# A change to a kernel

A Trainium2 kernel in raw Bass. Each change is traced through the code before it is run; then its result is given, and at the end why.

## The inputs

From the reference program:

~~~python
kernel_name = 'mk_audio_tower_d2_tok_audfeat512_r4_27d2d0'
~~~

The reference program's inputs, by name, type and shape:

~~~text
x: float32 [64, 375, 2]
L0_tok_W: float32 [256, 128]
L0_tok_b: float32 [128]
L0_tok_gamma: float32 [128]
L0_tok_beta: float32 [128]
L0_attn_proxy: float32 [16, 128]
L0_ffn_W_q: float32 [128, 1024]
L0_ffn_keys: float32 [8, 64, 2, 64]
L0_ffn_down_embed: float32 [16384, 128]
L0_ffn_up_embed: float32 [16384, 128]
L1_attn_We1: float32 [512, 128]
L1_attn_be1: float32 [512]
L1_attn_We2: float32 [128, 512]
L1_attn_be2: float32 [128]
L1_attn_Wk1: float32 [512, 128]
L1_attn_bk1: float32 [512]
L1_attn_Wk2: float32 [256, 512]
L1_attn_bk2: float32 [256]
L1_ffn_gate_w: float32 [128, 8]
L1_ffn_gate_b: float32 [8]
L1_ffn_w1: float32 [8, 128, 256]
L1_ffn_b1: float32 [8, 256]
L1_ffn_w2: float32 [8, 256, 128]
L1_ffn_b2: float32 [8, 128]
~~~

## The kernel

This version passes the check below. Parts that the changes do not touch are left out, as marked.

~~~python
from contextlib import ExitStack
import concourse.bass as bass
from concourse import mybir
F32 = mybir.dt.float32
ALU = mybir.AluOpType
ACT = mybir.ActivationFunctionType
AX = mybir.AxisListType
D = 128
CLIPS, PATCHES = 64, 4
BLOCK = 128
TILES = CLIPS * PATCHES // 128
PROXIES = 16
HEADS, KEYS, DKEY, TOPK = 8, 64, 64, 16
GROUPS, GHEADS = 2, 4
WEIGHED = ((0, 4), (4, 6), (6, 8))
HIDDEN = 512
CH = HIDDEN // 128
EXPERTS, FCH = 8, 2
NORMS = 5
TOK_EPS, LN_EPS = 1e-3, 1e-5
REMOVED = -3.4028234663852886e38
TAKEN = 3.0e38
RECTS = [(i, max(i, 1), TOPK // (i + 1)) for i in (0, 1, 2, 4, 8)]
PAIRS = sum(ni * nj for _, ni, nj in RECTS)
FIRST = dict(w=2 * D, tok_b=D)
CONST = dict(ident=128, gamma=D, beta=D, causal=128, proxy=PROXIES)
LATER = dict(clip=128, down=PAIRS, be1=CH, bk1=CH, bk2=2, b1=EXPERTS * FCH, gate=EXPERTS)
ROWS = dict(up=D, b2=D, be2=D, gate_b=EXPERTS)
MLPW = dict(we1=HIDDEN, wk1=HIDDEN, we2=CH * D, wk2=CH * 2 * D)
def columns(pack):
    at, out = 0, {}
# ... lines 32 to 35 left out
def build(nc, patches_in, first_in, const_in, later_in, rows_in, keyw_in, mlpw_in, w1_in, w2_in, out):
    with ExitStack() as ctx:
        def sb(name, shape):
            return ctx.enter_context(nc.sbuf_tensor(name, shape, F32))
        def bank(name):
            return ctx.enter_context(nc.psum_tensor(name, [128, 512], F32))
        def sem(name):
            return ctx.enter_context(nc.semaphore(name))
# ... lines 44 to 61 left out
        causal, proxy_t = const[:, CC["causal"]], const[:, CC["proxy"]]
# ... lines 63 to 70 left out
        keymat = sb("keymat", [128, HEADS, 2, KEYS])
        stats = sb("stats", [128, TILES, NORMS, 6])
# ... lines 73 to 78 left out
        xt = sb("xt", [128, TILES, 4, 128])
# ... lines 80 to 83 left out
        prods_t = sb("prods_t", [PROXIES, TILES, 128])
        mix_t = sb("mix_t", [PROXIES, TILES, 128])
        att_t = sb("att_t", [128, TILES, 128])
        scores = sb("scores", [128, TILES, HEADS, 2, KEYS])
# ... lines 88 to 116 left out
        hid = sb("hid", [128, TILES, EXPERTS, FCH, 128])
        acc = sb("acc", [128, TILES, EXPERTS + 1, D])
        busy = ctx.enter_context(nc.sbuf_tensor("busy", [128, 256], mybir.dt.bfloat16))
        chain = [bank(f"chain{t}") for t in range(TILES)]
        wide = [bank(f"wide{i}") for i in range(6)]
        patches_s = [sem(f"patches_in{t}") for t in range(TILES)]
        keyw_s = [sem(f"keyw_in{b}") for b in range(2)]
        first_in_s, const_s, later_s, rows_s, mlpw_s, w1_s, w2_s, stored = (
            sem(n) for n in ("first_in", "const_in", "later_in", "rows_in", "mlpw_in",
                             "w1_in", "w2_in", "stored"))
        consts_set, proxy_q_ready, busy_set = sem("consts_set"), sem("proxy_q_ready"), sem("busy_set")
        keymat_done, keymat_ready = sem("keymat_done"), sem("keymat_ready")
        stats_ready, var_ready, lnvar_ready, rstd_ready, h_ready, xn_ready, xt_done, xt_ready = (
            each(n) for n in ("stats_ready", "var_ready", "lnvar_ready", "rstd_ready", "h_ready",
                              "xn_ready", "xt_done", "xt_ready"))
# ... lines 132 to 156 left out
            "gate_left_ready", "gate_exp_ready", "gate_w_ready", "gate_sum", "gate_inv",
            "gate_t_done", "gate_t_ready", "b2_done", "hid_done", "expert_done",
            "gate_raw_ready", "b2_ready"))
        hid_ready = [sem(f"hid_ready{n}") for n in ("_even", "_odd")]
        acc_ready = each("acc_ready")
        score_bank = [[wide[0], wide[1]], [wide[2], wide[3]]]
        fold_bank = [wide[2], wide[3]]
        down_bank = wide[4]
        mlp_bank = [(wide[4], chain[t], wide[5]) for t in range(TILES)]
        hid_bank = [wide[0:2], wide[0:2] + wide[4:6]]
        expert_bank = wide[2:4]
        block = ctx.enter_context(nc.Block())
        @block.sync
        def _(sp):
# ... lines 171 to 207 left out
            def divide(t, n):
                hs = slice(*WEIGHED[n])
                pool.wait_ge(inv16_ready, len(WEIGHED) * t + n + 1)
                pool.tensor_tensor(
                    share[:, t, hs, :], chosen[:, t, hs, :],
                    inv16[:, t, hs].unsqueeze(2).to_broadcast([128, hs.stop - hs.start, PAIRS]),
                    ALU.mult).then_inc(share_ready[n], 1)
# ... lines 215 to 220 left out
        def _(pe):
            def stay_warm(n, bank=wide[5]):
                for _ in range(n):
                    nc.tensor.matmul(bank[:, 0:256], busy[:, 0:128], busy[:, :],
                                     start=True, stop=True)
# ... lines 226 to 244 left out
            def turn_x(t, n):
                pe.wait_ge(xn_ready[t], n + 1)
                nc.tensor.transpose(chain[t][:, 128:256], xn[:, t, n, :], ident)\
                    .then_inc(xt_done[t], 1)
            def proxy_products(t):
                pe.wait_ge(xt_ready[t], 1)
                if t == 0:
                    pe.wait_ge(proxy_q_ready, 1)
                nc.tensor.matmul(chain[t][:, 256:256 + PROXIES], xt[:, t, 0, :], proxy_q[:, :],
                                 start=True, stop=True)
                nc.tensor.matmul(chain[t][0:PROXIES, 384:512], proxy_t, xt[:, t, 0, :],
                                 start=True, stop=True).then_inc(prods_done, 1)
            def turn_mix(t):
                pe.wait_ge(mix_ready, t + 1)
                nc.tensor.transpose(chain[t][0:PROXIES, 0:128], mix[:, t, :], ident)\
                    .then_inc(mix_t_done, 1)
            def proxy_attention(t):
                pe.wait_ge(prods_t_ready, t + 1)
                pe.wait_ge(mix_t_ready, t + 1)
                nc.tensor.matmul(chain[t][:, 128:256], prods_t[:, t, :], mix_t[:, t, :],
                                 start=True, stop=True).then_inc(att_done, 1)
            def proxy_output(t):
                pe.wait_ge(att_ready, t + 1)
                nc.tensor.matmul(chain[t][:, 256:384], att_t[:, t, :], xn[:, t, 0, :],
                                 start=True, stop=True).then_inc(att_out, 1)
            def key_scores(t):
                pe.wait_ge(xt_ready[t], 2)
                for b in range(2):
                    if t == 0:
                        pe.wait_ge(keymat_ready, b + 1)
                    nc.tensor.matmul(
                        score_bank[t][b][:, :], xt[:, t, 1, :],
                        keymat[:, b * GHEADS:(b + 1) * GHEADS, :, :].rearrange("f h a k -> f (h a k)"),
                        start=True, stop=True).then_inc(scores_done, 1)
                if t == 0:
                    pe.wait_ge(later_s, 16)
                nc.tensor.matmul(down_bank[0:PAIRS, t * 128:(t + 1) * 128], later[:, LC["down"]],
                                 xt[:, t, 1, :], start=True, stop=True).then_inc(down_done, 1)
            def sum_heads(t, n):
                h0, h1 = WEIGHED[n]
# ... lines 285 to 290 left out
            def expert_up(t):
                pe.wait_ge(expert_t_ready, t + 1)
                if t == 0:
                    pe.wait_ge(rows_s, 16)
                nc.tensor.matmul(chain[t][:, 256:384], expert_t[:, t, :], rows[0:PAIRS, RC["up"]],
                                 start=True, stop=True).then_inc(up_done, 1)
# ... lines 297 to 329 left out
            def turn_clip(t):
                pe.wait_ge(clip_ready, t + 1)
                nc.tensor.transpose(chain[t][:, 128:256], clip_p[:, t, :], ident)\
                    .then_inc(clip_t_done, 1)
            def clip_output(t):
                pe.wait_ge(clip_t_ready, t + 1)
                pe.wait_ge(embs_ready, t + 1)
                nc.tensor.matmul(chain[t][:, 256:384], clip_t[:, t, :], embs[:, t, :],
                                 start=True, stop=True).then_inc(clip_out, 1)
            def gate_logits(t):
                pe.wait_ge(xt_ready[t], 4)
                nc.tensor.matmul(chain[t][:, 0:EXPERTS], ones[0:1, :], rows[0:1, RC["gate_b"]],
                                 start=True, stop=False)
                nc.tensor.matmul(chain[t][:, 0:EXPERTS], xt[:, t, 3, :], later[:, LC["gate"]],
                                 start=False, stop=True).then_inc(gate_done, 1)
            def expert_hidden(t, e):
                banks = hid_bank[t]
                if t == 0 and e == 0:
                    pe.wait_ge(w1_s, 16)
                if e >= len(banks):
                    pe.wait_ge(hid_ready[e % 2], EXPERTS // 2 * t + (e - len(banks)) // 2 + 1)
                for f in range(FCH):
                    last = nc.tensor.matmul(banks[e % len(banks)][:, f * 128:(f + 1) * 128],
                                            w1[:, e, f, :], xt[:, t, 3, :], start=True, stop=True)
                last.then_inc(hid_done, 1)
            def expert_output(t, e):
                if t == 0 and e == 0:
                    pe.wait_ge(w2_s, 16)
                if e >= 2:
                    pe.wait_ge(acc_ready[t], e - 1)
                elif t == 1:
                    pe.wait_ge(acc_ready[0], EXPERTS - 1 + e)
                pe.wait_ge(hid_ready[e % 2], EXPERTS // 2 * t + e // 2 + 1)
                for f in range(FCH):
                    last = nc.tensor.matmul(expert_bank[e % 2][:, 0:D], hid[:, t, e, f, :],
                                            w2[:, e, f, :], start=(f == 0), stop=(f == FCH - 1))
                last.then_inc(expert_done, 1)
            def turn_gate(t):
                pe.wait_ge(gate_w_ready, t + 1)
                nc.tensor.transpose(chain[t][0:EXPERTS, 0:128], gate_w[:, t, :], ident)\
                    .then_inc(gate_t_done, 1)
            def gate_bias(t):
                pe.wait_ge(gate_t_ready, t + 1)
                nc.tensor.matmul(chain[t][:, 384:512], gate_t[:, t, :], rows[0:EXPERTS, RC["b2"]],
                                 start=True, stop=True).then_inc(b2_done, 1)
            pe.wait_ge(busy_set, 1)
            stay_warm(14)
            project(0)
            stay_warm(2)
            project(1)
            stay_warm(8)
            pe.wait_ge(const_s, 16)
            fold_keys(0, 4)
            turn_x(0, 0)
            stay_warm(3)
            proxy_products(0)
            stay_warm(2)
            turn_x(1, 0)
            stay_warm(2)
            turn_mix(0)
            proxy_products(1)
            stay_warm(1)
            proxy_attention(0)
            stay_warm(5)
            proxy_output(0)
            turn_mix(1)
            fold_keys(4, 2)
            proxy_attention(1)
            fold_keys(6, 2)
            proxy_output(1)
            turn_x(0, 1)
            stay_warm(2)
            key_scores(0)
            turn_x(1, 1)
            stay_warm(2)
            key_scores(1)
            pe.wait_ge(gelu_ready, TILES)
            pe.wait_ge(left8_ready, 2)
            stay_warm(14, wide[3])
            sum_heads(0, 0)
            sum_heads(0, 1)
# ... lines 411 to 429 left out
            expert_hidden(0, 0)
            sum_heads(1, 0)
            expert_hidden(0, 1)
            expert_output(0, 0)
            sum_heads(1, 1)
            sum_heads(1, 2)
            expert_hidden(0, 2)
            expert_output(0, 1)
            expert_hidden(0, 3)
            expert_up(1)
            turn_gate(0)
            expert_output(0, 2)
            expert_hidden(0, 4)
            gate_bias(0)
            expert_output(0, 3)
            turn_x(1, 2)
            expert_hidden(0, 5)
            mlp_hidden(1)
            expert_output(0, 4)
            keys_queries(1)
            expert_hidden(0, 6)
            clip_logits(1)
            values(1)
            expert_output(0, 5)
            expert_hidden(0, 7)
            turn_clip(1)
            expert_output(0, 6)
            clip_output(1)
            expert_output(0, 7)
            stay_warm(10, wide[5])
            turn_x(1, 3)
            stay_warm(2, wide[5])
            gate_logits(1)
            for e in range(3):
                expert_hidden(1, e)
            for e in range(EXPERTS):
                if e + 3 < EXPERTS:
                    expert_hidden(1, e + 3)
                expert_output(1, e)
                if e == 1:
                    turn_gate(1)
                if e == 2:
                    gate_bias(1)
        @block.scalar
        def _(act):
            act.dma_start(patches[:, 0, :, :], patches_in[:, 0, :, :]).then_inc(patches_s[0], 16)
            act.dma_start(const[:, :], const_in).then_inc(const_s, 16)
            nc.scalar.preload_act_table_set("natural_log_exp_and_others")
            def inverse_std(t, n):
                act.wait_ge(var_ready[t], n + 1)
                e = 0 if n == 0 else 1
# ... lines 481 to 485 left out
            def keep_xt(t, n):
                act.wait_ge(xt_done[t], n + 1)
                nc.scalar.activation(xt[:, t, n, :], chain[t][:, 128:256], ACT.Copy)\
                    .then_inc(xt_ready[t], 1)
            def proxy_softmax(t):
                act.wait_ge(prod_max, t + 1)
                act.wait_ge(prods_t_ready, t + 1)
                nc.scalar.activation(mix[:, t, :], chain[t][:, 256:256 + PROXIES], ACT.Exp,
                                     bias=negmax[:, t, 0:1], accum_out=total[:, t, 0:1])\
                    .then_inc(mix_ready, 1)
            def keep_keymat(b):
                act.wait_ge(keymat_done, GHEADS * (b + 1))
                nc.scalar.activation(
                    keymat[:, b * GHEADS:(b + 1) * GHEADS, :, :].rearrange("f h a k -> f (h a k)"),
                    fold_bank[b][:, :], ACT.Copy).then_inc(keymat_ready, 1)
            def keep_scores(t, b):
                act.wait_ge(scores_done, 2 * t + b + 1)
                for q in range(2):
                    hs = b * GHEADS + 2 * q
                    nc.scalar.activation(
                        scores[:, t, hs:hs + 2, :, :].rearrange("p h a k -> p (h a k)"),
                        score_bank[t][b][:, q * 256:(q + 1) * 256], ACT.Copy)\
                        .then_inc(scores_ready, 1)
            def expert_gelu(t):
                act.wait_ge(down_done, TILES)
                nc.scalar.activation(gelu[:, t, :], down_bank[0:PAIRS, t * 128:(t + 1) * 128],
                                     ACT.Gelu).then_inc(gelu_ready, 1)
            def pair_exp(t, g):
                act.wait_ge(shifted_ready, GROUPS * t + g + 1)
                hs = slice(g * GHEADS, (g + 1) * GHEADS)
                nc.scalar.activation(expo[:, t, hs, :], shifted[:, t, hs, :], ACT.Exp)\
                    .then_inc(expo_ready, 1)
            def mlp_relu(t, i):
                to, bias = ((hk, bk1), (he, be1))[i // 2]
                act.wait_ge(mlp_done[i], t + 1)
                for c, u in enumerate(((0, 1), (2, 3), (0, 1, 2, 3))[i]):
                    nc.scalar.activation(to[:, t, u, :], mlp_bank[t][i][:, c * 128:(c + 1) * 128],
                                         ACT.Relu, bias=bias[:, u:u + 1]).then_inc(mlp_ready[i], 1)
            def keep_keys(t):
                act.wait_ge(key_done, t + 1)
                nc.scalar.activation(kq[:, t, 0, :], mlp_bank[t][0][:, 0:128], ACT.Identity,
                                     bias=bk2[:, 0:1]).then_inc(key_ready, 1)
            def keep_queries(t):
                act.wait_ge(query_done, t + 1)
                nc.scalar.activation(kq[:, t, 1, :], mlp_bank[t][1][:, 0:128], ACT.Identity,
                                     bias=bk2[:, 1:2]).then_inc(query_ready, 1)
            def keep_embs(t):
                act.wait_ge(embs_done, t + 1)
                nc.scalar.activation(embs[:, t, :], mlp_bank[t][2][:, 0:D], ACT.Copy)\
                    .then_inc(embs_ready, 1)
            def clip_softmax(t):
                act.wait_ge(logit_max, t + 1)
                nc.scalar.activation(clip_p[:, t, :], logits[:, t, :], ACT.Exp,
                                     bias=negmax[:, t, 1:2], accum_out=total[:, t, 1:2])\
                    .then_inc(clip_ready, 1)
            def keep_clip_t(t):
                act.wait_ge(clip_t_done, t + 1)
                nc.scalar.activation(clip_t[:, t, :], chain[t][:, 128:256], ACT.Copy)\
                    .then_inc(clip_t_ready, 1)
            def gate_softmax(t):
                act.wait_ge(gate_neg_ready, t + 1)
                nc.scalar.activation(gate_exp[:, t, :], gate[:, t, 0:EXPERTS], ACT.Exp,
                                     bias=gate_neg[:, t:t + 1]).then_inc(gate_exp_ready, 1)
            def keep_gate_t(t):
                act.wait_ge(gate_t_done, t + 1)
                nc.scalar.activation(gate_t[:, t, :], chain[t][0:EXPERTS, 0:128], ACT.Copy)\
                    .then_inc(gate_t_ready, 1)
            def expert_relu(t, e):
                act.wait_ge(hid_done, EXPERTS * t + e + 1)
                banks = hid_bank[t]
                for f in range(FCH):
                    unit = e * FCH + f
                    last = nc.scalar.activation(
                        hid[:, t, e, f, :], banks[e % len(banks)][:, f * 128:(f + 1) * 128],
                        ACT.Relu, bias=b1[:, unit:unit + 1])
                last.then_inc(hid_ready[0], 1)
            act.wait_ge(const_s, 16)
            nc.scalar.activation(proxy_q[:, :], proxy_t, ACT.Copy, scale=PROXIES ** -0.5)\
                .then_inc(proxy_q_ready, 1)
            act.wait_ge(consts_set, 3)
            inverse_std(0, 0)
            inverse_std(0, 1)
# ... lines 568 to 574 left out
            inverse_std(0, 2)
            keep_keymat(1)
            keep_xt(0, 1)
            keep_scores(0, 0)
            keep_scores(0, 1)
            inverse_std(1, 2)
            keep_xt(1, 1)
            keep_scores(1, 0)
            keep_scores(1, 1)
            for t in range(TILES):
                expert_gelu(t)
            nc.scalar.preload_act_table_set("natural_log_exp_and_others")
            act.wait_ge(later_s, 16)
            pair_exp(0, 0)
            pair_exp(0, 1)
            inverse_std(0, 3)
# ... lines 591 to 593 left out
            keep_keys(0)
            keep_queries(0)
            pair_exp(1, 0)
            clip_softmax(0)
            keep_embs(0)
            keep_clip_t(0)
            inverse_std(0, 4)
            pair_exp(1, 1)
            keep_xt(0, 3)
            gate_softmax(0)
            expert_relu(0, 0)
            expert_relu(0, 2)
            inverse_std(1, 3)
            keep_gate_t(0)
            expert_relu(0, 4)
            keep_xt(1, 2)
            mlp_relu(1, 0)
            mlp_relu(1, 2)
            keep_keys(1)
            keep_queries(1)
            expert_relu(0, 6)
            clip_softmax(1)
            keep_embs(1)
            keep_clip_t(1)
            inverse_std(1, 4)
            keep_xt(1, 3)
            expert_relu(1, 0)
            gate_softmax(1)
            expert_relu(1, 2)
            keep_gate_t(1)
            expert_relu(1, 4)
            expert_relu(1, 6)
        @block.vector
        def _(dve):
            dve.memset(busy[:, :], 1.0).then_inc(busy_set, 1)
            def moments(t, n, src):
                nc.vector.bn_stats(stats[:, t, n, :], src).then_inc(stats_ready[t], 1)
                dve.wait_ge(stats_ready[t], n + 1)
                nc.vector.bn_aggr(mv[:, t, n, :], stats[:, t, n, :]).then_inc(var_ready[t], 1)
            def normalize(t, n):
                dve.wait_ge(rstd_ready[t], n + 1)
                nc.vector.tensor_scalar(xn[:, t, n - 1, :], h[:, t, n - 1, :], mv[:, t, n, 0:1],
                                        rstd[:, t, n:n + 1], ALU.subtract, ALU.mult)\
                    .then_inc(xn_ready[t], 1)
# ... lines 638 to 647 left out
            def token_out(t):
                dve.wait_ge(centred_ready, t + 1)
                dve.wait_ge(rstd_ready[t], 1)
                nc.vector.scalar_tensor_tensor(h[:, t, 0, :], centred[:, t, :], rstd[:, t, 0:1],
                                               beta, ALU.mult, ALU.add).then_inc(h_ready[t], 1)
            def h_moments(t, n):
                dve.wait_ge(h_ready[t], n)
                moments(t, n, h[:, t, n - 1, :])
            def proxy_max(t):
                dve.wait_ge(prods_done, t + 1)
                nc.vector.tensor_reduce(negmax[:, t, 0:1], chain[t][:, 256:256 + PROXIES],
                                        axis=AX.X, op=ALU.max, negate=True).then_inc(prod_max, 1)
                nc.vector.tensor_copy(prods_t[:, t, :], chain[t][0:PROXIES, 384:512])\
                    .then_inc(prods_t_ready, 1)
            def keep_mix_t(t):
                dve.wait_ge(mix_t_done, t + 1)
# ... lines 664 to 676 left out
            def best_keys(t, hd):
# ... lines 678 to 681 left out
                for a in range(2):
                    dve.wait_ge(best8, 2 * HEADS * t + 2 * hd + a + 1)
                    nc.vector.match_replace(rest[:, t, hd, a, :], best[:, t, hd, a, 0:8],
                                            scores[:, t, hd, a, :], REMOVED).then_inc(rest_ready, 1)
                for a in range(2):
                    dve.wait_ge(rest_ready, 2 * HEADS * t + 2 * hd + a + 1)
                    nc.vector.max(best[:, t, hd, a, 8:16], rest[:, t, hd, a, :]).then_inc(best16, 1)
            def best_pairs(t, h0):
                two = (h0, h0 + 1)
                dve.wait_ge(pairs_ready, len(RECTS) * (GROUPS * t + h0 // GHEADS + 1))
                for hd in two:
                    nc.vector.max(pair_top[:, t, hd, 0:8], pairs[:, t, hd, :]).then_inc(pair8, 1)
                for hd in two:
                    dve.wait_ge(pair8, HEADS * t + hd + 1)
                    nc.vector.match_replace(left8[:, t, hd, :], pair_top[:, t, hd, 0:8],
                                            pairs[:, t, hd, :], REMOVED).then_inc(left8_ready, 1)
                for hd in two:
                    dve.wait_ge(left8_ready, HEADS * t + hd + 1)
                    nc.vector.max(pair_top[:, t, hd, 8:16], left8[:, t, hd, :]).then_inc(pair16, 1)
                for hd in two:
                    dve.wait_ge(pair16, HEADS * t + hd + 1)
                    nc.vector.match_replace(left16[:, t, hd, :], pair_top[:, t, hd, 8:16],
                                            left8[:, t, hd, :], REMOVED).then_inc(left16_ready, 1)
            def pair_weights(t, n):
                h0, h1 = WEIGHED[n]
                hs, at = slice(h0, h1), len(WEIGHED) * t + n + 1
                dve.wait_ge(left16_ready, HEADS * t + h1)
                dve.wait_ge(expo_ready, GROUPS * t + (h1 - 1) // GHEADS + 1)
                nc.vector.scalar_tensor_tensor(chosen[:, t, hs, :], left16[:, t, hs, :], REMOVED,
                                               expo[:, t, hs, :], ALU.is_equal, ALU.mult)\
                    .then_inc(chosen_ready, 1)
                dve.wait_ge(chosen_ready, at)
                nc.vector.tensor_reduce(norm16[:, t, hs], chosen[:, t, hs, :], axis=AX.X, op=ALU.add)\
                    .then_inc(norm16_ready, 1)
                dve.wait_ge(norm16_ready, at)
                nc.vector.reciprocal(inv16[:, t, hs], norm16[:, t, hs]).then_inc(inv16_ready, 1)
            def divide(t, n):
                hs = slice(*WEIGHED[n])
                dve.wait_ge(inv16_ready, len(WEIGHED) * t + n + 1)
                nc.vector.tensor_tensor(
                    share[:, t, hs, :], chosen[:, t, hs, :],
                    inv16[:, t, hs].unsqueeze(2).to_broadcast([128, hs.stop - hs.start, PAIRS]),
                    ALU.mult).then_inc(share_ready[n], 1)
            def expert_mix(t):
                dve.wait_ge(expert_w_done, t + 1)
                if t == 0:
                    dve.wait_ge(gelu_ready, TILES)
                nc.vector.tensor_tensor(expert_t[:, t, :], chain[t][0:PAIRS, 0:128], gelu[:, t, :],
                                        ALU.mult).then_inc(expert_t_ready, 1)
            def add_experts(t):
                dve.wait_ge(up_done, t + 1)
                nc.vector.tensor_tensor(h[:, t, 2, :], chain[t][:, 256:384], h[:, t, 1, :], ALU.add)\
                    .then_inc(h_ready[t], 1)
                h_moments(t, 3)
            def mlp_relu():
                dve.wait_ge(mlp_done[1], 2)
                for c, u in enumerate((2, 3)):
                    nc.vector.tensor_scalar(hk[:, 1, u, :], mlp_bank[1][1][:, c * 128:(c + 1) * 128],
                                            bk1[:, u:u + 1], 0.0, ALU.add, ALU.max)\
                        .then_inc(mlp_ready[1], 1)
            def clip_max(t):
                dve.wait_ge(logits_done, t + 1)
                nc.vector.tensor_tensor(logits[:, t, :], chain[t][:, 0:128], other_clip, ALU.add)\
                    .then_inc(logits_ready, 1)
                dve.wait_ge(logits_ready, t + 1)
                nc.vector.tensor_reduce(negmax[:, t, 1:2], logits[:, t, :], axis=AX.X, op=ALU.max,
                                        negate=True).then_inc(logit_max, 1)
            def add_clip(t):
                dve.wait_ge(clip_ready, t + 1)
                nc.vector.reciprocal(inv[:, t, 1:2], total[:, t, 1:2]).then_inc(clip_inv, 1)
                dve.wait_ge(clip_out, t + 1)
                dve.wait_ge(clip_inv, t + 1)
                nc.vector.scalar_tensor_tensor(h[:, t, 3, :], chain[t][:, 256:384], inv[:, t, 1:2],
                                               h[:, t, 2, :], ALU.mult, ALU.add)\
                    .then_inc(h_ready[t], 1)
                h_moments(t, 4)
            def gate_sort(t):
                dve.wait_ge(gate_done, t + 1)
                nc.vector.tensor_copy(gate[:, t, 0:EXPERTS], chain[t][:, 0:EXPERTS])\
# ... lines 761 to 784 left out
            def expert_relu(t, e):
# ... lines 786 to 789 left out
                    last = nc.vector.tensor_scalar(
                        hid[:, t, e, f, :], banks[e % len(banks)][:, f * 128:(f + 1) * 128],
                        b1[:, unit:unit + 1], 0.0, ALU.add, ALU.max)
                last.then_inc(hid_ready[1], 1)
            def add_expert(t, e):
                dve.wait_ge(expert_done, EXPERTS * t + e + 1)
                before = acc[:, t, e, :]
# ... lines 797 to 801 left out
                    before = acc[:, t, 0, :]
                else:
                    dve.wait_ge(acc_ready[t], e)
                nc.vector.scalar_tensor_tensor(acc[:, t, e + 1, :], expert_bank[e % 2][:, 0:D],
                                               gate_w[:, t, e:e + 1], before, ALU.mult, ALU.add)\
                    .then_inc(acc_ready[t], 1)
            def add_biases(t):
                dve.wait_ge(b2_done, t + 1)
                dve.wait_ge(acc_ready[t], 5)
                nc.vector.tensor_tensor(acc[:, t, 0, :], chain[t][:, 384:512], acc[:, t, 5, :],
                                        ALU.add).then_inc(b2_ready, 1)
# ... lines 813 to 839 left out
            best_pairs(0, 2)
            pair_weights(0, 0)
            best_pairs(0, 4)
            pair_weights(0, 1)
            best_pairs(0, 6)
            pair_weights(0, 2)
            divide(0, 2)
            best_keys(1, 0)
            expert_mix(0)
            best_keys(1, 1)
            add_experts(0)
            best_keys(1, 2)
            normalize(0, 3)
            for hd in range(3, HEADS):
                best_keys(1, hd)
            best_pairs(1, 0)
            clip_max(0)
            best_pairs(1, 2)
            pair_weights(1, 0)
            best_pairs(1, 4)
            add_clip(0)
            best_pairs(1, 6)
            normalize(0, 4)
            pair_weights(1, 1)
            pair_weights(1, 2)
            divide(1, 2)
            gate_sort(0)
            gate_weights(0)
            expert_relu(0, 1)
            add_expert(0, 0)
            expert_mix(1)
            add_expert(0, 1)
            add_experts(1)
            expert_relu(0, 3)
            normalize(1, 3)
            add_expert(0, 2)
            add_expert(0, 3)
            expert_relu(0, 5)
            mlp_relu()
            add_expert(0, 4)
            add_biases(0)
            clip_max(1)
            add_expert(0, 5)
            expert_relu(0, 7)
            add_expert(0, 6)
            add_clip(1)
            add_expert(0, 7)
            normalize(1, 4)
            gate_sort(1)
            expert_relu(1, 1)
            gate_weights(1)
            expert_relu(1, 3)
            for e in range(EXPERTS):
                if e == 5:
                    add_biases(1)
                add_expert(1, e)
                if e in (0, 2):
                    expert_relu(1, e + 5)
def kernel(**inputs):
    import numpy as np
    import concourse.bacc as bacc
# ... lines 901 to 952 left out
    args = [nc.dram_tensor(f"{n}_dram", v.shape, mybir.dt.from_np(v.dtype), kind="ExternalInput").ap()
            for n, v in arrays.items()]
    out = nc.dram_tensor("out_dram", (CLIPS, PATCHES, D), F32, kind="ExternalOutput").ap()
# ... lines 956 to 959 left out
~~~

## The check

Each version is built for the chip and then run in the instruction-level simulator with its race detector on. The run must end, and the outputs must be finite and agree with the reference within bounds. A version can fail by a data race, a semaphore race, a deadlock, NaN or inf, wrong values, a read of memory that it has not written, or a refusal by the build. The simulator fills memory that was never written with NaN and refuses most reads of bytes that still belong to an earlier tile.

## Change 1, to the kernel above

~~~diff
--- before.py
+++ after.py
@@ -157,14 +157,15 @@
             "gate_left_ready", "gate_exp_ready", "gate_w_ready", "gate_sum", "gate_inv",
             "gate_t_done", "gate_t_ready", "b2_done", "hid_done", "expert_done",
             "gate_raw_ready", "b2_ready"))
-        hid_ready = [sem(f"hid_ready{n}") for n in ("_even", "_odd")]
+        hid_ready, odd_ready = sem("hid_ready"), sem("odd_ready")
         acc_ready = each("acc_ready")
-        score_bank = [[wide[0], wide[1]], [wide[2], wide[3]]]
+        score_bank = [(wide[0], wide[1], wide[4], wide[5]), (wide[2], wide[3], wide[0], wide[1])]
         fold_bank = [wide[2], wide[3]]
         down_bank = wide[4]
+        prods_bank = (wide[4], chain[1])
         mlp_bank = [(wide[4], chain[t], wide[5]) for t in range(TILES)]
-        hid_bank = [wide[0:2], wide[0:2] + wide[4:6]]
-        expert_bank = wide[2:4]
+        hid_bank = [wide[0:2], (wide[0], wide[1], wide[4])]
+        expert_bank = [wide[2:4], (wide[2], wide[3], wide[5], chain[0])]
         block = ctx.enter_context(nc.Block())
         @block.sync
         def _(sp):
@@ -252,7 +253,7 @@
                     pe.wait_ge(proxy_q_ready, 1)
                 nc.tensor.matmul(chain[t][:, 256:256 + PROXIES], xt[:, t, 0, :], proxy_q[:, :],
                                  start=True, stop=True)
-                nc.tensor.matmul(chain[t][0:PROXIES, 384:512], proxy_t, xt[:, t, 0, :],
+                nc.tensor.matmul(prods_bank[t][0:PROXIES, 384:512], proxy_t, xt[:, t, 0, :],
                                  start=True, stop=True).then_inc(prods_done, 1)
             def turn_mix(t):
                 pe.wait_ge(mix_ready, t + 1)
@@ -269,15 +270,20 @@
                                  start=True, stop=True).then_inc(att_out, 1)
             def key_scores(t):
                 pe.wait_ge(xt_ready[t], 2)
-                for b in range(2):
-                    if t == 0:
-                        pe.wait_ge(keymat_ready, b + 1)
+                for q in range(HEADS // 2):
+                    if t == 0 and q % 2 == 0:
+                        pe.wait_ge(keymat_ready, q // 2 + 1)
+                    elif t == 1 and q >= 2:
+                        pe.wait_ge(scores_ready, q - 1)
                     nc.tensor.matmul(
-                        score_bank[t][b][:, :], xt[:, t, 1, :],
-                        keymat[:, b * GHEADS:(b + 1) * GHEADS, :, :].rearrange("f h a k -> f (h a k)"),
+                        score_bank[t][q][:, 0:4 * KEYS], xt[:, t, 1, :],
+                        keymat[:, 2 * q:2 * q + 2, :, :].rearrange("f h a k -> f (h a k)"),
                         start=True, stop=True).then_inc(scores_done, 1)
+            def down(t):
                 if t == 0:
                     pe.wait_ge(later_s, 16)
+                    pe.wait_ge(scores_ready, 3)
+                pe.wait_ge(xt_ready[t], 2)
                 nc.tensor.matmul(down_bank[0:PAIRS, t * 128:(t + 1) * 128], later[:, LC["down"]],
                                  xt[:, t, 1, :], start=True, stop=True).then_inc(down_done, 1)
             def sum_heads(t, n):
@@ -342,26 +348,32 @@
                                  start=True, stop=False)
                 nc.tensor.matmul(chain[t][:, 0:EXPERTS], xt[:, t, 3, :], later[:, LC["gate"]],
                                  start=False, stop=True).then_inc(gate_done, 1)
+            def hidden_wait(t, e):
+                if t == 1:
+                    pe.wait_ge(hid_ready, EXPERTS // 2 + e + 1)
+                else:
+                    pe.wait_ge((hid_ready, odd_ready)[e % 2], e // 2 + 1)
             def expert_hidden(t, e):
                 banks = hid_bank[t]
                 if t == 0 and e == 0:
                     pe.wait_ge(w1_s, 16)
                 if e >= len(banks):
-                    pe.wait_ge(hid_ready[e % 2], EXPERTS // 2 * t + (e - len(banks)) // 2 + 1)
+                    hidden_wait(t, e - len(banks))
                 for f in range(FCH):
                     last = nc.tensor.matmul(banks[e % len(banks)][:, f * 128:(f + 1) * 128],
                                             w1[:, e, f, :], xt[:, t, 3, :], start=True, stop=True)
                 last.then_inc(hid_done, 1)
             def expert_output(t, e):
+                banks = expert_bank[t]
                 if t == 0 and e == 0:
                     pe.wait_ge(w2_s, 16)
-                if e >= 2:
-                    pe.wait_ge(acc_ready[t], e - 1)
+                if e >= len(banks):
+                    pe.wait_ge(acc_ready[t], e - len(banks) + 1)
                 elif t == 1:
-                    pe.wait_ge(acc_ready[0], EXPERTS - 1 + e)
-                pe.wait_ge(hid_ready[e % 2], EXPERTS // 2 * t + e // 2 + 1)
+                    pe.wait_ge(acc_ready[0], min(EXPERTS, EXPERTS - 1 + e))
+                hidden_wait(t, e)
                 for f in range(FCH):
-                    last = nc.tensor.matmul(expert_bank[e % 2][:, 0:D], hid[:, t, e, f, :],
+                    last = nc.tensor.matmul(banks[e % len(banks)][:, 0:D], hid[:, t, e, f, :],
                                             w2[:, e, f, :], start=(f == 0), stop=(f == FCH - 1))
                 last.then_inc(expert_done, 1)
             def turn_gate(t):
@@ -373,38 +385,39 @@
                 nc.tensor.matmul(chain[t][:, 384:512], gate_t[:, t, :], rows[0:EXPERTS, RC["b2"]],
                                  start=True, stop=True).then_inc(b2_done, 1)
             pe.wait_ge(busy_set, 1)
-            stay_warm(14)
+            stay_warm(11)
             project(0)
             stay_warm(2)
             project(1)
             stay_warm(8)
             pe.wait_ge(const_s, 16)
-            fold_keys(0, 4)
+            fold_keys(0, 3)
             turn_x(0, 0)
-            stay_warm(3)
+            fold_keys(3, 1)
             proxy_products(0)
-            stay_warm(2)
+            stay_warm(6)
+            turn_mix(0)
             turn_x(1, 0)
             stay_warm(2)
-            turn_mix(0)
+            proxy_attention(0)
             proxy_products(1)
+            fold_keys(4, 2)
             stay_warm(1)
-            proxy_attention(0)
-            stay_warm(5)
             proxy_output(0)
+            fold_keys(6, 2)
             turn_mix(1)
-            fold_keys(4, 2)
+            stay_warm(2)
             proxy_attention(1)
-            fold_keys(6, 2)
+            stay_warm(4)
+            turn_x(0, 1)
             proxy_output(1)
-            turn_x(0, 1)
-            stay_warm(2)
             key_scores(0)
             turn_x(1, 1)
-            stay_warm(2)
+            down(0)
+            down(1)
             key_scores(1)
             pe.wait_ge(gelu_ready, TILES)
-            pe.wait_ge(left8_ready, 2)
+            pe.wait_ge(left8_ready, 4)
             stay_warm(14, wide[3])
             sum_heads(0, 0)
             sum_heads(0, 1)
@@ -430,46 +443,46 @@
             expert_hidden(0, 0)
             sum_heads(1, 0)
             expert_hidden(0, 1)
-            expert_output(0, 0)
             sum_heads(1, 1)
             sum_heads(1, 2)
+            expert_output(0, 0)
+            expert_up(1)
             expert_hidden(0, 2)
             expert_output(0, 1)
             expert_hidden(0, 3)
-            expert_up(1)
             turn_gate(0)
+            turn_x(1, 2)
             expert_output(0, 2)
+            mlp_hidden(1)
+            gate_bias(0)
             expert_hidden(0, 4)
-            gate_bias(0)
+            keys_queries(1)
             expert_output(0, 3)
-            turn_x(1, 2)
             expert_hidden(0, 5)
-            mlp_hidden(1)
-            expert_output(0, 4)
-            keys_queries(1)
-            expert_hidden(0, 6)
             clip_logits(1)
             values(1)
+            expert_output(0, 4)
+            turn_clip(1)
+            expert_hidden(0, 6)
+            clip_output(1)
             expert_output(0, 5)
             expert_hidden(0, 7)
-            turn_clip(1)
             expert_output(0, 6)
-            clip_output(1)
+            stay_warm(3, wide[5])
             expert_output(0, 7)
-            stay_warm(10, wide[5])
             turn_x(1, 3)
             stay_warm(2, wide[5])
             gate_logits(1)
-            for e in range(3):
+            for e in range(2):
                 expert_hidden(1, e)
             for e in range(EXPERTS):
-                if e + 3 < EXPERTS:
-                    expert_hidden(1, e + 3)
+                if e + 2 < EXPERTS:
+                    expert_hidden(1, e + 2)
+                if e == 2:
+                    turn_gate(1)
+                if e == 4:
+                    gate_bias(1)
                 expert_output(1, e)
-                if e == 1:
-                    turn_gate(1)
-                if e == 2:
-                    gate_bias(1)
         @block.scalar
         def _(act):
             act.dma_start(patches[:, 0, :, :], patches_in[:, 0, :, :]).then_inc(patches_s[0], 16)
@@ -489,7 +502,8 @@
                     .then_inc(xt_ready[t], 1)
             def proxy_softmax(t):
                 act.wait_ge(prod_max, t + 1)
-                act.wait_ge(prods_t_ready, t + 1)
+                if t == 1:
+                    act.wait_ge(prods_t_ready, 2)
                 nc.scalar.activation(mix[:, t, :], chain[t][:, 256:256 + PROXIES], ACT.Exp,
                                      bias=negmax[:, t, 0:1], accum_out=total[:, t, 0:1])\
                     .then_inc(mix_ready, 1)
@@ -498,14 +512,11 @@
                 nc.scalar.activation(
                     keymat[:, b * GHEADS:(b + 1) * GHEADS, :, :].rearrange("f h a k -> f (h a k)"),
                     fold_bank[b][:, :], ACT.Copy).then_inc(keymat_ready, 1)
-            def keep_scores(t, b):
-                act.wait_ge(scores_done, 2 * t + b + 1)
-                for q in range(2):
-                    hs = b * GHEADS + 2 * q
-                    nc.scalar.activation(
-                        scores[:, t, hs:hs + 2, :, :].rearrange("p h a k -> p (h a k)"),
-                        score_bank[t][b][:, q * 256:(q + 1) * 256], ACT.Copy)\
-                        .then_inc(scores_ready, 1)
+            def keep_scores(t, q):
+                act.wait_ge(scores_done, HEADS // 2 * t + q + 1)
+                nc.scalar.activation(
+                    scores[:, t, 2 * q:2 * q + 2, :, :].rearrange("p h a k -> p (h a k)"),
+                    score_bank[t][q][:, 0:4 * KEYS], ACT.Copy).then_inc(scores_ready, 1)
             def expert_gelu(t):
                 act.wait_ge(down_done, TILES)
                 nc.scalar.activation(gelu[:, t, :], down_bank[0:PAIRS, t * 128:(t + 1) * 128],
@@ -558,7 +569,7 @@
                     last = nc.scalar.activation(
                         hid[:, t, e, f, :], banks[e % len(banks)][:, f * 128:(f + 1) * 128],
                         ACT.Relu, bias=b1[:, unit:unit + 1])
-                last.then_inc(hid_ready[0], 1)
+                last.then_inc(hid_ready, 1)
             act.wait_ge(const_s, 16)
             nc.scalar.activation(proxy_q[:, :], proxy_t, ACT.Copy, scale=PROXIES ** -0.5)\
                 .then_inc(proxy_q_ready, 1)
@@ -575,16 +586,15 @@
             inverse_std(0, 2)
             keep_keymat(1)
             keep_xt(0, 1)
-            keep_scores(0, 0)
-            keep_scores(0, 1)
+            for q in range(HEADS // 2):
+                keep_scores(0, q)
             inverse_std(1, 2)
             keep_xt(1, 1)
-            keep_scores(1, 0)
-            keep_scores(1, 1)
             for t in range(TILES):
                 expert_gelu(t)
             nc.scalar.preload_act_table_set("natural_log_exp_and_others")
-            act.wait_ge(later_s, 16)
+            for q in range(HEADS // 2):
+                keep_scores(1, q)
             pair_exp(0, 0)
             pair_exp(0, 1)
             inverse_std(0, 3)
@@ -594,40 +604,46 @@
             keep_keys(0)
             keep_queries(0)
             pair_exp(1, 0)
+            pair_exp(1, 1)
             clip_softmax(0)
             keep_embs(0)
             keep_clip_t(0)
             inverse_std(0, 4)
-            pair_exp(1, 1)
             keep_xt(0, 3)
+            expert_relu(0, 0)
             gate_softmax(0)
-            expert_relu(0, 0)
+            inverse_std(1, 3)
             expert_relu(0, 2)
-            inverse_std(1, 3)
             keep_gate_t(0)
-            expert_relu(0, 4)
             keep_xt(1, 2)
             mlp_relu(1, 0)
+            expert_relu(0, 4)
             mlp_relu(1, 2)
             keep_keys(1)
             keep_queries(1)
-            expert_relu(0, 6)
             clip_softmax(1)
             keep_embs(1)
             keep_clip_t(1)
+            expert_relu(0, 6)
             inverse_std(1, 4)
             keep_xt(1, 3)
             expert_relu(1, 0)
             gate_softmax(1)
+            expert_relu(1, 1)
             expert_relu(1, 2)
             keep_gate_t(1)
-            expert_relu(1, 4)
-            expert_relu(1, 6)
+            for e in range(3, EXPERTS):
+                expert_relu(1, e)
         @block.vector
         def _(dve):
             dve.memset(busy[:, :], 1.0).then_inc(busy_set, 1)
             def moments(t, n, src):
                 nc.vector.bn_stats(stats[:, t, n, :], src).then_inc(stats_ready[t], 1)
+                variance(t, n)
+            def h_stats(t, n):
+                dve.wait_ge(h_ready[t], n)
+                nc.vector.bn_stats(stats[:, t, n, :], h[:, t, n - 1, :]).then_inc(stats_ready[t], 1)
+            def variance(t, n):
                 dve.wait_ge(stats_ready[t], n + 1)
                 nc.vector.bn_aggr(mv[:, t, n, :], stats[:, t, n, :]).then_inc(var_ready[t], 1)
             def normalize(t, n):
@@ -651,13 +667,13 @@
                 nc.vector.scalar_tensor_tensor(h[:, t, 0, :], centred[:, t, :], rstd[:, t, 0:1],
                                                beta, ALU.mult, ALU.add).then_inc(h_ready[t], 1)
             def h_moments(t, n):
-                dve.wait_ge(h_ready[t], n)
-                moments(t, n, h[:, t, n - 1, :])
+                h_stats(t, n)
+                variance(t, n)
             def proxy_max(t):
                 dve.wait_ge(prods_done, t + 1)
                 nc.vector.tensor_reduce(negmax[:, t, 0:1], chain[t][:, 256:256 + PROXIES],
                                         axis=AX.X, op=ALU.max, negate=True).then_inc(prod_max, 1)
-                nc.vector.tensor_copy(prods_t[:, t, :], chain[t][0:PROXIES, 384:512])\
+                nc.vector.tensor_copy(prods_t[:, t, :], prods_bank[t][0:PROXIES, 384:512])\
                     .then_inc(prods_t_ready, 1)
             def keep_mix_t(t):
                 dve.wait_ge(mix_t_done, t + 1)
@@ -686,7 +702,7 @@
                 for a in range(2):
                     dve.wait_ge(rest_ready, 2 * HEADS * t + 2 * hd + a + 1)
                     nc.vector.max(best[:, t, hd, a, 8:16], rest[:, t, hd, a, :]).then_inc(best16, 1)
-            def best_pairs(t, h0):
+            def first_pairs(t, h0):
                 two = (h0, h0 + 1)
                 dve.wait_ge(pairs_ready, len(RECTS) * (GROUPS * t + h0 // GHEADS + 1))
                 for hd in two:
@@ -695,6 +711,8 @@
                     dve.wait_ge(pair8, HEADS * t + hd + 1)
                     nc.vector.match_replace(left8[:, t, hd, :], pair_top[:, t, hd, 0:8],
                                             pairs[:, t, hd, :], REMOVED).then_inc(left8_ready, 1)
+            def last_pairs(t, h0):
+                two = (h0, h0 + 1)
                 for hd in two:
                     dve.wait_ge(left8_ready, HEADS * t + hd + 1)
                     nc.vector.max(pair_top[:, t, hd, 8:16], left8[:, t, hd, :]).then_inc(pair16, 1)
@@ -702,18 +720,25 @@
                     dve.wait_ge(pair16, HEADS * t + hd + 1)
                     nc.vector.match_replace(left16[:, t, hd, :], pair_top[:, t, hd, 8:16],
                                             left8[:, t, hd, :], REMOVED).then_inc(left16_ready, 1)
+            def best_pairs(t, h0):
+                first_pairs(t, h0)
+                last_pairs(t, h0)
             def pair_weights(t, n):
                 h0, h1 = WEIGHED[n]
-                hs, at = slice(h0, h1), len(WEIGHED) * t + n + 1
+                hs = slice(h0, h1)
                 dve.wait_ge(left16_ready, HEADS * t + h1)
                 dve.wait_ge(expo_ready, GROUPS * t + (h1 - 1) // GHEADS + 1)
                 nc.vector.scalar_tensor_tensor(chosen[:, t, hs, :], left16[:, t, hs, :], REMOVED,
                                                expo[:, t, hs, :], ALU.is_equal, ALU.mult)\
                     .then_inc(chosen_ready, 1)
-                dve.wait_ge(chosen_ready, at)
+            def weight_sum(t, n):
+                hs = slice(*WEIGHED[n])
+                dve.wait_ge(chosen_ready, len(WEIGHED) * t + n + 1)
                 nc.vector.tensor_reduce(norm16[:, t, hs], chosen[:, t, hs, :], axis=AX.X, op=ALU.add)\
                     .then_inc(norm16_ready, 1)
-                dve.wait_ge(norm16_ready, at)
+            def weight_inverse(t, n):
+                hs = slice(*WEIGHED[n])
+                dve.wait_ge(norm16_ready, len(WEIGHED) * t + n + 1)
                 nc.vector.reciprocal(inv16[:, t, hs], norm16[:, t, hs]).then_inc(inv16_ready, 1)
             def divide(t, n):
                 hs = slice(*WEIGHED[n])
@@ -732,7 +757,6 @@
                 dve.wait_ge(up_done, t + 1)
                 nc.vector.tensor_tensor(h[:, t, 2, :], chain[t][:, 256:384], h[:, t, 1, :], ALU.add)\
                     .then_inc(h_ready[t], 1)
-                h_moments(t, 3)
             def mlp_relu():
                 dve.wait_ge(mlp_done[1], 2)
                 for c, u in enumerate((2, 3)):
@@ -746,15 +770,15 @@
                 dve.wait_ge(logits_ready, t + 1)
                 nc.vector.tensor_reduce(negmax[:, t, 1:2], logits[:, t, :], axis=AX.X, op=ALU.max,
                                         negate=True).then_inc(logit_max, 1)
-            def add_clip(t):
+            def clip_inverse(t):
                 dve.wait_ge(clip_ready, t + 1)
                 nc.vector.reciprocal(inv[:, t, 1:2], total[:, t, 1:2]).then_inc(clip_inv, 1)
+            def add_clip(t):
                 dve.wait_ge(clip_out, t + 1)
                 dve.wait_ge(clip_inv, t + 1)
                 nc.vector.scalar_tensor_tensor(h[:, t, 3, :], chain[t][:, 256:384], inv[:, t, 1:2],
                                                h[:, t, 2, :], ALU.mult, ALU.add)\
                     .then_inc(h_ready[t], 1)
-                h_moments(t, 4)
             def gate_sort(t):
                 dve.wait_ge(gate_done, t + 1)
                 nc.vector.tensor_copy(gate[:, t, 0:EXPERTS], chain[t][:, 0:EXPERTS])\
@@ -790,7 +814,7 @@
                     last = nc.vector.tensor_scalar(
                         hid[:, t, e, f, :], banks[e % len(banks)][:, f * 128:(f + 1) * 128],
                         b1[:, unit:unit + 1], 0.0, ALU.add, ALU.max)
-                last.then_inc(hid_ready[1], 1)
+                last.then_inc(odd_ready, 1)
             def add_expert(t, e):
                 dve.wait_ge(expert_done, EXPERTS * t + e + 1)
                 before = acc[:, t, e, :]
@@ -802,7 +826,7 @@
                     before = acc[:, t, 0, :]
                 else:
                     dve.wait_ge(acc_ready[t], e)
-                nc.vector.scalar_tensor_tensor(acc[:, t, e + 1, :], expert_bank[e % 2][:, 0:D],
+                nc.vector.scalar_tensor_tensor(acc[:, t, e + 1, :], expert_bank[t][e % len(expert_bank[t])][:, 0:D],
                                                gate_w[:, t, e:e + 1], before, ALU.mult, ALU.add)\
                     .then_inc(acc_ready[t], 1)
             def add_biases(t):
@@ -840,61 +864,79 @@
             best_pairs(0, 2)
             pair_weights(0, 0)
             best_pairs(0, 4)
+            weight_sum(0, 0)
             pair_weights(0, 1)
-            best_pairs(0, 6)
+            weight_inverse(0, 0)
+            first_pairs(0, 6)
+            weight_sum(0, 1)
+            last_pairs(0, 6)
+            weight_inverse(0, 1)
             pair_weights(0, 2)
+            weight_sum(0, 2)
+            weight_inverse(0, 2)
             divide(0, 2)
             best_keys(1, 0)
             expert_mix(0)
             best_keys(1, 1)
             add_experts(0)
             best_keys(1, 2)
+            h_moments(0, 3)
+            best_keys(1, 3)
             normalize(0, 3)
-            for hd in range(3, HEADS):
+            for hd in range(4, HEADS):
                 best_keys(1, hd)
             best_pairs(1, 0)
             clip_max(0)
             best_pairs(1, 2)
             pair_weights(1, 0)
+            clip_inverse(0)
             best_pairs(1, 4)
+            weight_sum(1, 0)
             add_clip(0)
-            best_pairs(1, 6)
+            pair_weights(1, 1)
+            h_stats(0, 4)
+            weight_inverse(1, 0)
+            variance(0, 4)
+            first_pairs(1, 6)
+            weight_sum(1, 1)
             normalize(0, 4)
-            pair_weights(1, 1)
+            last_pairs(1, 6)
+            weight_inverse(1, 1)
             pair_weights(1, 2)
+            weight_sum(1, 2)
+            weight_inverse(1, 2)
             divide(1, 2)
             gate_sort(0)
+            expert_mix(1)
             gate_weights(0)
+            add_experts(1)
+            h_moments(1, 3)
             expert_relu(0, 1)
             add_expert(0, 0)
-            expert_mix(1)
+            normalize(1, 3)
+            expert_relu(0, 3)
             add_expert(0, 1)
-            add_experts(1)
-            expert_relu(0, 3)
-            normalize(1, 3)
             add_expert(0, 2)
+            mlp_relu()
             add_expert(0, 3)
             expert_relu(0, 5)
-            mlp_relu()
             add_expert(0, 4)
             add_biases(0)
             clip_max(1)
             add_expert(0, 5)
             expert_relu(0, 7)
             add_expert(0, 6)
+            clip_inverse(1)
             add_clip(1)
+            h_moments(1, 4)
             add_expert(0, 7)
             normalize(1, 4)
             gate_sort(1)
-            expert_relu(1, 1)
             gate_weights(1)
-            expert_relu(1, 3)
             for e in range(EXPERTS):
                 if e == 5:
                     add_biases(1)
                 add_expert(1, e)
-                if e in (0, 2):
-                    expert_relu(1, e + 5)
 def kernel(**inputs):
     import numpy as np
     import concourse.bacc as bacc
~~~

### Trace

1. Hunks in diff order.
- Semaphores and banks: `hid_ready` becomes one semaphore plus `odd_ready`. `score_bank` has four banks per tile. `prods_bank` is new. `hid_bank[1]` is wide 0, 1, 4. `expert_bank[1]` is wide 2, 3, 5 and chain 0.
- `proxy_products`: the 16-row product goes to `prods_bank[t]`.
- `key_scores`: four 256-column matmuls, with `down` split off.
- `hidden_wait`, `expert_hidden`, `expert_output`: new counts and banks.
- PE order: folds, `down`, outputs and warm-up matmuls move; `left8_ready` is waited to 4.
- ACT: `proxy_softmax` drops a wait for t=0. `keep_scores(t, q)` is per quarter. `keep_scores(1, q)` goes after the gelus. The `later_s` wait goes. ACT takes all tile 1 relus.
- DVE: moments, pairs, weights and clip are split into parts and reordered. The tile 1 relus are removed.

2. Hidden counts. For t=0 ACT does experts 0, 2, 4, 6, giving `hid_ready` 1..4, and DVE does 1, 3, 5, 7, giving `odd_ready` 1..4. `hidden_wait(0, 5)` asks for odd 3, which is expert 5. For t=1, `EXPERTS // 2 + e + 1` gives 5, 8, 12 at e=0, 3, 7, matching ACT's order 0, 1, 2, 3.. after four. Each semaphore has one incrementing engine. This closes.

3. Expert banks.
- `expert_output(1, 0)` writes wide2, last read by `add_expert(0, 6)`: `acc_ready[0]` ≥ 7. At e=1 wide3 needs 8, and 8 is asked.
- At e=2 wide5 was read by `keep_embs(1)`, covered by `embs_ready` in `clip_output(1)`.
- At e=3 chain 0: `add_biases(0)` precedes `add_expert(0, 5)` on DVE, so 8 covers it. `keep_gate_t(0)` is covered by the wait in `gate_bias(0)`.
- At e=4 wide2 waits `acc_ready[1]` ≥ 1, and e=7 waits 4. These are right.

4. Hidden banks for t=1. Wide0 was last read by relu (0, 6), awaited by `expert_output(0, 6)`. Wide1 was last read by relu (0, 7), awaited by `expert_output(0, 7)`. Wide4 was last read by `keep_keys(1)`; `clip_logits(1)` is partly left out, but the logits use `kq`, and a wait on `key_ready` belongs there. Nothing printed contradicts it.

5. Products. `prods_bank[0]` is wide4, rows 0:16, columns 384:512. DVE copies it into `prods_t`. `key_scores(0)` at q=2 overwrites wide4. `proxy_attention(0)` has waited `prods_t_ready` ≥ 1 earlier on PE. `proxy_softmax(0)` reads chain 0 after `prod_max`, while DVE's copy is now in another bank. For t=1 the bank is shared and the wait remains. Closed.

6. Score banks, tile 0. q=0..3 write wide 0, 1, 4, 5. `scores_done` reaches 4, matching `HEADS // 2 * t + q + 1`. `down(0)` rewrites wide4 after `pe.wait_ge(scores_ready, 3)`, which is `keep_scores(0, 2)`. Tile 1: q=0 writes wide2 and q=1 wide3, the fold banks, freed by `keymat_ready` 2 at tile 0's q=2. q=2 waits `scores_ready` 1 for wide0, and q=3 waits 2 for wide1. Each quarter fits one bank: 256 fp32. Closed.

7. Does the removed `later_s` wait on ACT leave biases unordered? ACT's gelu waits `down_done` ≥ 2, and PE's `down(0)` waited `later_s` ≥ 16. The order is transitive. Closed.

8. Who protects the banks of `keep_scores(1, q)` once it sits after the gelus? Before, ACT ran `keep_scores(1, 0)`, `keep_scores(1, 1)`, then `expert_gelu(t)`. The PE line `pe.wait_ge(gelu_ready, TILES)` therefore meant that the score reads were finished, since ACT is a strict FIFO. Now the ACT order is gelu(0), gelu(1), table preload, `keep_scores(1, 0..3)`. `gelu_ready` = 2 says nothing about them.

9. PE's order is `key_scores(1)`, `gelu_ready` ≥ 2, `left8_ready` ≥ 4, then `stay_warm(14, wide[3])`. That writes wide3 columns 0:256 on all partitions. `keep_scores(1, 1)` reads `score_bank[1][1][:, 0:256]`, which is wide3 columns 0:256. The last scores waits on PE are `scores_ready` ≥ 1 and ≥ 2 in `key_scores(1)`, both for tile 0. The read of wide3 is increment 6.

10. Does `left8_ready` ≥ 4 bring the order? Its fourth increment is `match_replace` of head 3, tile 0, inside `best_pairs(0, 2)` on DVE. That needs `pair8` and `pairs_ready` for group 0 of tile 0, made from tile 0 scores, `scores_ready` ≤ 4. `best_keys(1, 0)`, the first DVE consumer of tile 1 scores, is issued later, after `divide(0, 2)`. The first printed DVE wait on something ACT makes after `keep_scores(1, 3)` is `expo_ready` in `pair_weights(0, 0)`, which follows `best_pairs(0, 2)`. DVE's earlier lines and `build_pairs` are partly left out, but tile 0 pairs have no dataflow need of tile 1's scores.

11. The two accesses are therefore ordered only by elapsed time: the DVE key search probably outlasts ACT's copy, but no semaphore says so. The Trainium skill (PSUM page) has TensorE writing and ScalarE reading one bank × quadrant as a collision, and asks for a semaphore guard per bank. If the overlap happened, the copied scores would also be overwritten by warm-up sums.

12. Are wide 0, 1 and 2 exposed the same way? `expert_hidden(0, 0)` writes wide0 after the gate logits of tile 0, which wait `xt_ready[0]` ≥ 4. `keep_xt(0, 3)` is behind `keep_scores(1, 3)` on ACT. Wide2 comes later still. Only wide3 is exposed. Wide5, read by `keep_scores(0, 3)`, is ahead of the gelus, so `gelu_ready` covers it.

13. Cycles in the new order.
- PE `expert_output(0, 0)` needs ACT relu (0, 0), which is before `inverse_std(1, 3)`. `expert_up(1)` follows `expert_mix(1)`, which needs `sum_heads(1, 2)`, already issued.
- `keys_queries(1)` needs DVE `mlp_relu()` after `add_expert(0, 2)`, and `expert_output(0, 2)` precedes it. It also needs ACT `mlp_relu(1, 0)` after relu (0, 2), and `expert_hidden(0, 2)` precedes.
- `turn_clip(1)` needs `clip_max(1)` after `add_expert(0, 4)`, and that output is issued first.
- In the last loop `add_biases(1)` needs `gate_bias(1)` at e=4, which needs `keep_gate_t(1)` after relu (1, 2); `turn_gate(1)` at e=2 precedes. No cycle.

14. DVE splits. `weight_sum` and `weight_inverse` run in order n=0, 1, 2, so `norm16_ready` and `inv16_ready` count as before. `h_stats(0, 4)` then `variance(0, 4)` keep their waits. `clip_inverse` precedes each `add_clip`. `expo_ready` 4 for `pair_weights(1, 1)` is met by the earlier `pair_exp(1, 1)`. Closed.

15. The finding is step 9. It holds on every schedule as a missing order, whether or not the times overlap, and a detector working from semaphore order would report wide3. Deadlock and wrong counts were not found. The remaining doubt is that an unprinted DVE or Pool wait orders it, or that the detector goes by time. The forecast is a data race on wide3 between PE's warm-up matmuls and ACT's copy of tile 1 scores.

Verdict before the run: it fails with a data race (chance of passing: 30 in 100).

### Result

The version failed with a data race.

~~~text
PsumBankConflict: PSUM bank conflict (core 0): PE WRITE(wide3) and the earlier Activation READ(wide3) both use PSUM bank 5, partitions 0-31, and nothing orders them: the earlier instruction is Activation instruction #31 and engine PE is only synchronized with Activation instructions through #29.
Prior Instruction I-578 : ACT Activation wait:S[scores_done]>=6 out=[dt.float32@scores_set+1280:[[2048, 128], [1, 256]]] in=[dt.float32@wide3_set:[[512, 128], [1, 256]], 0, 1, 0] func=ActivationFunctionType.Copy  update:S[scores_ready]++1
Current Instruction I-224 :  PE Matmult wait:S[left8_ready]>=4 out=[dt.float32@wide3_set:[[512, 128], [1, 256]]] in=[dt.bfloat16@busy_set:[[256, 128], [1, 256]], dt.bfloat16@busy_set:[[256, 128], [1, 128]]] start_tensor_calc=True stop_tensor_calc=True tile_size=(128, 128) tile_position=(0, 0) 
~~~

## Trying a fix

Steps 8 and 9 found it: Activation #31, waiting `scores_done` >= 6, is `keep_scores(1, 1)` reading wide3; PE's `stay_warm(14, wide[3])` is synchronized only through #29, likely the second gelu. A repair must make PE wait for `scores_ready` 6.

~~~diff
--- before.py
+++ after.py
@@ -419,4 +419,5 @@
             pe.wait_ge(gelu_ready, TILES)
             pe.wait_ge(left8_ready, 4)
+            pe.wait_ge(scores_ready, HEADS // 2 + 2)
             stay_warm(14, wide[3])
             sum_heads(0, 0)
~~~

Tile 0 gives `scores_ready` four increments, so 6 is `keep_scores(1, 1)`. All four `scores_done` increments it could need come from `key_scores(1)`, issued earlier on PE, so no cycle arises. Wide2 was read one increment earlier; wide0 and wide1 are next written behind `xt_ready[0]` >= 4, incremented after `keep_scores(1, 3)`. The remaining risk is a second fault further on, in the moved DVE parts or in left-out waits, which the first report hid. Chance of passing: 82 in 100.

The patched version passed the check.

The run confirms that ordering PE's warm-up behind the wide3 read removes the fault and that no cycle follows; it was not run on a chip. It is a cure: it adds the missing wait and leaves the moves of change 1 in place. "A repair must make PE wait for `scores_ready` 6" is too strong: warming up into wide5, whose last read stands before the gelus, would also remove this pair, though that was not run. "All four `scores_done` increments it could need" is false: count 6 takes four from `key_scores(0)` and two from `key_scores(1)`. The claim about wide0 and wide1 partly rests on left-out PE lines.

## Why change 1 failed

In the passing kernel the score copies stood before the gelus, so `gelu_ready` = 2 implied them through ACT's in-order queue. The deciding rule, from the PSUM page of the Trainium skill, is that accesses of two engines to one bank × quadrant need an order. On a chip an overlap raises `PSUM_COLLISION` and can corrupt the copied scores. The hazard is real there; whether the times overlap was not run.

The trace in hindsight. Steps 8 to 10 decided it, and they hold.

Step 1 is false where it says "ACT takes all tile 1 relus", and for DVE "The tile 1 relus are removed". Only the expert relus move; DVE keeps `mlp_relu()` for units 2 and 3 of tile 1, as step 13 itself uses.

Steps 4, 12 and 13 rest partly on left-out lines (`clip_logits`, the tile 0 gate calls, `keys_queries`). For wide4 in step 4 a printed line closes it: `expert_output(0, 6)` awaits relu (0, 6), which ACT runs after `keep_keys(1)`.

The result settles the doubt of step 15: no unseen wait orders the pair. The patched version passes, so in the simulator no other fault of these steps appears.

To carry over. When reads are moved behind an instruction whose semaphore another engine uses as proof that they are done, recheck each wait on that semaphore against every bank or buffer of those reads that is reused after it, warm-up matmuls included.
